# A change to a kernel

A Trainium2 kernel in raw Bass. Each change is traced through the code before it is run; then its result is given, and at the end why.

## The kernel

This version passes the check below.

~~~python
from contextlib import ExitStack
import concourse.bass as bass
from concourse import mybir
ALU = mybir.AluOpType
ACT = mybir.ActivationFunctionType
AX = mybir.AxisListType
F32 = mybir.dt.float32
F16 = mybir.dt.float16
ds = bass.ds
P = 128
EPS = 1e-5
TOPK = 2
def build(nc, x, Wq, bq, Wk, bk, Wv, bv, Wpos, Wf, bf, u, v, gamma, beta, W13, W2, Wr, peT, ident, sel, tri, out):
    B, S, D = x.shape
    H, HD = u.shape
    E, F, _ = W2.shape
    T = S // P
    GH = 4
    NG = H // GH
    N = B * NG
    U = GH * T
    FT = -(-F // P)
    FW = [min(P, F - P * f) for f in range(FT)]
    NU = B * E // N
    SCALE = 1.0 / float(D) ** 0.5
    SLOT = P // GH
    assert D == P and S == T * P and SLOT == 4 * HD and NU == 2 and E == 8 and NG == 4
    HIDDEN_AT = {0: (0, 0), 2: (0, 1), 5: (0, 2), 7: (1, 0), 10: (1, 1), 12: (1, 2)}
    DOWN_AT = {8: [(0, 0), (0, 1)], 9: [(0, 2), (0, 3)], 14: [(1, 0), (1, 1)], 15: [(1, 2), (1, 3)]}
    with ExitStack() as ctx:
        def sb(name, shape, dt=F32):
            return ctx.enter_context(nc.sbuf_tensor(name, shape, dt))
        def sem(name):
            return ctx.enter_context(nc.semaphore(name))
        scratch = nc.dram_tensor("scratch", [GH, S * (S + 1)], F32).ap()
        acc = sb("acc", [P, B, T, D])
        xnT = sb("xnT", [P, 2, B, S], F16)
        quT = sb("quT", [P, 2, B, S], F16)
        qvT = sb("qvT", [P, 2, B, S], F16)
        kT = sb("kT", [P, 2, B, S], F16)
        heads = sb("heads", [P, N, U * HD])
        vv = heads[:, :, :].bitcast(F16).rearrange("p n (c g k d) -> p n c g k d", c=T, g=GH, k=2)
        w13 = sb("w13", [P, 2, E, 2 * F], F16)
        w2 = sb("w2", [P, 2, E, FT, D], F16)
        pall = sb("pall", [P, NG, S], F16)
        idf = sb("idf", [P, P])
        selb = sb("selb", [P, 2, 2, NG, P], F16)
        cw = sb("cw", [P, B * T, E])
        wf_sb = sb("wf_sb", [P, D])
        sums = sb("sums", [P, 2, U])
        rs = sb("rs", [P, U])
        nmax = sb("nmax", [P, U])
        bdr = sb("bdr", [P, GH, T, S])
        bdw = sb("bdw", [P, 2, T, S + 1])
        qus = sb("qus", [P, S], F16)
        qvs = sb("qvs", [P, S], F16)
        ks = sb("ks", [P, S], F16)
        ps = sb("ps", [P, S], F16)
        PTh = sb("PTh", [P, 2, S], F16)
        PTl = sb("PTl", [P, 2, S], F16)
        tmp = sb("tmp", [P, U, HD])
        hb = sb("hb", [P, 2, S])
        hh = sb("hh", [P, FT, S], F16)
        hl = sb("hl", [P, FT, S], F16)
        bank = [ctx.enter_context(nc.psum_tensor(f"bank{i}", [P, 512], F32)) for i in range(8)]
        ac_ps, y_ps, bd_ps, tp_ps, x1_ps, x3_ps, misc = bank[0], bank[1], bank[2], bank[3:5], bank[5], bank[6], bank[7]
        bdr_f = bdr[:, :, :, :].rearrange("p a t s -> p (a t s)")
        xn1 = bdr_f[:, 0:2 * S].rearrange("p (r t d) -> p r t d", r=2, t=T)
        xn2 = bdr_f[:, 2 * S:4 * S].rearrange("p (r t d) -> p r t d", r=2, t=T)
        x2T = bdr_f[:, 4 * S:6 * S].rearrange("p (r s) -> p r s", r=2)
        bdw_f = bdw[:, :, :, :].rearrange("p a t s -> p (a t s)")
        wstage = bdw_f[:, 0:2 * 2 * F].rearrange("p (r f) -> p r f", r=2)
        w2stage = bdw_f[:, 4 * F:4 * F + 2 * FT * D].rearrange("p (r f d) -> p r f d", r=2, f=FT)
        Sb_f = bdr_f[:, 6 * S:8 * S]
        wq_sb, wk_sb, wv_sb, wp_sb = (Sb_f[:, i * D:(i + 1) * D] for i in range(4))
        pe_sb = Sb_f[:, 4 * D:4 * D + S]
        Pb_f = bdr_f[:, 8 * S:10 * S]
        rows = Pb_f[0:7, 0:D]
        bv_bc = Pb_f[:, D:2 * D]
        bf_bc = Pb_f[:, 2 * D:3 * D]
        cols = Pb_f[:, 3 * D:3 * D + 8]
        wr_f = Pb_f[:, 3 * D + 8:3 * D + 8 + E]
        mv1 = Pb_f[:, 3 * D + 32:3 * D + 32 + 2 * T].rearrange("p (t k) -> p t k", k=2)
        mv2 = Pb_f[:, 3 * D + 48:3 * D + 48 + 2 * T].rearrange("p (t k) -> p t k", k=2)
        st6 = Pb_f[:, 3 * D + 64:3 * D + 64 + 6 * T].rearrange("p (t k) -> p t k", k=6)
        sd1 = Pb_f[:, 3 * D + 96:3 * D + 96 + T]
        sd2 = Pb_f[:, 3 * D + 104:3 * D + 104 + T]
        rd1 = Pb_f[:, 3 * D + 112:3 * D + 112 + T]
        rd2 = Pb_f[:, 3 * D + 120:3 * D + 120 + T]
        tri_sb = Pb_f[:, 4 * D:4 * D + E * E].rearrange("p (e j) -> p e j", j=E)
        BT = B * T
        lg = Pb_f[:, 5 * D:5 * D + BT * E].rearrange("p (i e) -> p i e", e=E)
        wr_h = qus[:, 0:E]
        wr_l = qus[:, E:2 * E]
        pT_h, pT_l = qvs[:, :], ks[:, :]
        mx = hb[:, 0, 0:BT]
        den = hb[:, 0, 64:64 + BT]
        rden = hb[:, 0, 128:128 + BT]
        rank = hb[:, 1, 0:BT * E].rearrange("p (i e) -> p i e", e=E)
        cmp1 = bdr_f[:, 0:BT * E * E].rearrange("p (i e j) -> p i e j", e=E, j=E)
        cmp2 = bdw_f[:, 0:BT * E * E].rearrange("p (i e j) -> p i e j", e=E, j=E)
        aT = bdr[:, 0, 0:2, :]
        def j_ring(su, f):
            return (FT * su + f) % 2
        def v_part(b, c, k):
            return vv[:, ds(b * NG, NG), c, :, k, :] if not isinstance(b, int) else vv[:, b * NG:(b + 1) * NG, c, :, k, :]
        def v_rows(c):
            return hb[:, 0, c * D:(c + 1) * D].rearrange("p (n g d) -> p n g d", n=NG, g=GH)
        RA = 3
        LT, LL, LV = 2, 3, 4
        names = """v_hi v_lo thi ot ou c_in w_in0 w_in1 x_in w13_hi w13_lo w2_hi w2_lo
            rowsT cols_c cols_s wr_hi wr_lo p_mm p_hi p_lo p_rep p_all mask
            st ag ve sd rd nrm1 st2 ag2 ve2 sd2 rd2 nrm2 accd x1T xhi xlo x2Tm x2Tc qkv qu_hi qv_hi k_hi qu_lo qv_lo k_lo v_c lgm lgc
            route ex selq cwd
            zc qrep krep vrep qus_r ks_r qvs_r ps_r
            ac bd bdev ttr ex_d t te pv rsd oev x13 thd a_d h_d hhi hlo y accs
            met gath fT fTc fy fo""".split()
        s = {n: sem(n) for n in names}
        s_bdw = [sem("bd_written0"), sem("bd_written1")]
        s_bdr = [sem(f"bd_read{g}") for g in range(GH)]
        s_out = sem("out_written")
        s_w = [s["w_in0"], s["w_in1"]]
        NCONST = 17
        block = ctx.enter_context(nc.Block())
        def ge(eng, name, value):
            if isinstance(value, int) and value < 1:
                return
            eng.wait_ge(s[name] if isinstance(name, str) else name, value)
        def met(eng):
            eng.sem_inc(s["met"], 1)
        def hi_lo_terms(n):
            return [(0, 0), (0, 1), (1, 0), (1, 1)][:n]
        @block.sync
        def _(sp):
            sp.dma_start(acc[:, :, :, :].rearrange("p b t d -> p b (t d)"),
                         x.rearrange("b (p t) d -> p b (t d)", t=T)).then_inc(s["x_in"], 16)
            for r, a in enumerate((bq, bk, u, v, gamma, beta)):
                a1 = a.rearrange("h d -> (h d)") if len(a.shape) == 2 else a
                sp.dma_start(rows[r:r + 1, :], a1.rearrange("(a d) -> a d", a=1)).then_inc(s["c_in"], 16)
            sp.dma_start(rows[6:7, :], bq.rearrange("(a d) -> a d", a=1)).then_inc(s["c_in"], 16)
            for dst, a in ((wq_sb, Wq), (wk_sb, Wk), (wv_sb, Wv), (wp_sb, Wpos), (wf_sb[:, :], Wf), (wr_f, Wr),
                           (pe_sb, peT), (idf[:, :], ident), (selb[:, :, :, :, :], sel)):
                sp.dma_start(dst, a).then_inc(s["c_in"], 16)
            sp.dma_start(bv_bc, bv.partition_broadcast(P)).then_inc(s["c_in"], 16)
            sp.dma_start(bf_bc, bf.partition_broadcast(P)).then_inc(s["c_in"], 16)
            sp.dma_start(tri_sb.rearrange("p e j -> p (e j)"), tri.partition_broadcast(P)).then_inc(s["mask"], 16)
            for e in range(E):
                r = e % 2
                ge(sp, "w2_lo", e - 1)
                sp.dma_start(wstage[:, r, :], W13[e]).then_inc(s_w[r], 16)
                sp.dma_start(w2stage[:, r, 0:FT - 1, :],
                             W2[e, 0:(FT - 1) * P, :].rearrange("(f p) d -> p f d", p=P)).then_inc(s_w[r], 16)
                sp.dma_start(w2stage[0:FW[-1], r, FT - 1, :], W2[e, (FT - 1) * P:F, :]).then_inc(s_w[r], 16)
            def write_scores(n, g):
                ge(sp, "bdev", U * n + T * (g + 1))
                met(sp)
                if not isinstance(n, int) or n > 0:
                    ge(sp, s_bdr[g], 16 * n)
                    met(sp)
                sp.dma_start(scratch[g].rearrange("(p w) -> p w", p=P),
                             bdw[:, g % 2, :, :].rearrange("p t s -> p (t s)")).then_inc(s_bdw[g % 2], 16)
            def read_scores(n, g):
                ge(sp, s_bdw[g % 2], 16 * (2 * n + g // 2 + 1))
                met(sp)
                ge(sp, "t", U * (n - 1) + T * (g + 1))
                met(sp)
                sp.dma_start(bdr[:, g, :, :].rearrange("p t s -> p (t s)"),
                             scratch[g, S:S * (S + 1)].rearrange("(p w) -> p w", p=P)).then_inc(s_bdr[g], 16)
            ge(sp, "w2_lo", E)
            for g in range(GH):
                write_scores(0, g)
            ge(sp, "cwd", 1)
            for g in range(RA):
                read_scores(0, g)
            def body(n, last):
                for g in range(GH):
                    if g + RA < GH:
                        read_scores(n, g + RA)
                    elif not last:
                        read_scores(n + 1, g + RA - GH)
                    if not last:
                        write_scores(n + 1, g)
            body(0, False)
            with sp.Fori(1, N - 1) as n:
                body(n, False)
            body(N - 1, True)
            with sp.Fori(0, B) as b:
                sp.wait_ge(s["fo"], b + 1)
                met(sp)
                sp.dma_start(out[ds(b, 1)].rearrange("a (p t) d -> p (a t d)", t=T),
                             acc[:, ds(b, 1), :, :].rearrange("p a t d -> p (a t d)")).then_inc(s_out, 16)
            sp.wait_ge(s_out, 16 * B)
        @block.gpsimd
        def _(pool):
            for e in range(E):
                r = e % 2
                pool.wait_ge(s_w[r], 48 * (e // 2 + 1))
                pool.tensor_copy(w13[:, 0, e, :], wstage[:, r, :]).then_inc(s["w13_hi"], 1)
                pool.tensor_copy(w2[:, 0, e, 0:FT - 1, :], w2stage[:, r, 0:FT - 1, :]).then_inc(s["w2_hi"], 1)
                pool.tensor_copy(w2[0:FW[-1], 0, e, FT - 1, :], w2stage[0:FW[-1], r, FT - 1, :]).then_inc(s["w2_hi"], 1)
                pool.wait_ge(s["w13_hi"], e + 1)
                pool.tensor_tensor(w13[:, 1, e, :], wstage[:, r, :], w13[:, 0, e, :], ALU.subtract).then_inc(s["w13_lo"], 1)
                pool.wait_ge(s["w2_hi"], 2 * e + 2)
                pool.tensor_tensor(w2[:, 1, e, 0:FT - 1, :], w2stage[:, r, 0:FT - 1, :], w2[:, 0, e, 0:FT - 1, :],
                                   ALU.subtract)
                pool.wait_ge(s["w13_lo"], e + 1)
                pool.tensor_tensor(w2[0:FW[-1], 1, e, FT - 1, :], w2stage[0:FW[-1], r, FT - 1, :],
                                   w2[0:FW[-1], 0, e, FT - 1, :], ALU.subtract).then_inc(s["w2_lo"], 1)
            for b in range(B):
                pool.wait_ge(s["nrm1"], b + 1)
                pool.tensor_tensor(acc[:, b, :, :], acc[:, b, :, :],
                                   bf_bc.unsqueeze(1).broadcast_to([P, T, D]), ALU.add).then_inc(s["accd"], 1)
            pool.wait_ge(s["cwd"], 1)
            pool.memset(bdw[:, :, :, 0:1], 0.0).then_inc(s["zc"], 1)
            def copy_p(n):
                ge(pool, "p_all", NG)
                if not isinstance(n, int) or n > 0:
                    ge(pool, "bd", U * n)
                met(pool)
                pool.tensor_copy(ps[:, :], pall[:, ds(n % NG, 1), :].rearrange("p a s -> p (a s)")).then_inc(s["ps_r"], 1)
            def split_hidden(n, su, f):
                j = NU * FT * n + FT * su + f
                w = FW[f]
                ge(pool, "h_d", j + 1)
                ge(pool, "y", T * (NU * n + su))
                met(pool)
                pool.tensor_copy(hh[0:w, f, :], hb[0:w, j_ring(su, f), :]).then_inc(s["hhi"], 1)
                ge(pool, "hhi", j + 1)
                pool.tensor_tensor(hl[0:w, f, :], hb[0:w, j_ring(su, f), :], hh[0:w, f, :], ALU.subtract).then_inc(s["hlo"], 1)
            def body(n, last):
                for i in range(U):
                    if i in HIDDEN_AT:
                        split_hidden(n, *HIDDEN_AT[i])
                if not last:
                    copy_p(n + 2)
            copy_p(0)
            copy_p(1)
            body(0, False)
            with pool.Fori(1, N - 2) as n:
                body(n, False)
            body(N - 2, True)
            body(N - 1, True)
            def gather_heads(b, r):
                pool.wait_ge(s["oev"], N)
                ge(pool, "fT", b - r)
                met(pool)
                dst = (Pb_f if r else Sb_f)[:, 0:T * D].rearrange("p (t n m) -> p n t m", t=T, n=NG)
                for n in range(NG):
                    src = heads[:, ds(b * NG + n, 1), :].rearrange("p a m -> p (a m)")
                    ins = pool.tensor_copy(dst[:, n].rearrange("p t (g d) -> p t g d", d=HD),
                                           src.rearrange("p (g t d) -> p t g d", g=GH, t=T))
                ins.then_inc(s["gath"], 1)
            gather_heads(0, 0)
            gather_heads(1, 1)
            with pool.Fori(1, B // 2) as i:
                for r in range(2):
                    gather_heads(2 * i + r, r)
        @block.scalar
        def _(act):
            act.wait_ge(s["rowsT"], 1)
            act.activation(cols[:, 0:6], misc[:, 0:6], ACT.Copy).then_inc(s["cols_c"], 1)
            act.wait_ge(s["p_mm"], 1)
            act.activation(pT_h, bank[2][:, :], ACT.Copy).then_inc(s["p_hi"], 1)
            for g in range(NG):
                act.wait_ge(s["p_rep"], g + 1)
                act.activation(pall[:, g, :], bank[3 + g % 2][:, :], ACT.Copy).then_inc(s["p_all"], 1)
            act.wait_ge(s["cols_s"], 2)
            def batch(b, r):
                act.wait_ge(s["ve"], b + 1)
                act.activation(sd1, sd1, ACT.Sqrt).then_inc(s["sd"], 1)
                act.wait_ge(s["ve2"], b + 1)
                act.activation(sd2, sd2, ACT.Sqrt).then_inc(s["sd2"], 1)
                act.wait_ge(s["x1T"], b + 1)
                act.activation(xnT[:, 0, ds(b, 1), :].rearrange("p a s -> p (a s)"), bank[0][:, :],
                               ACT.Copy).then_inc(s["xhi"], 1)
                act.wait_ge(s["x2Tm"], b + 1)
                act.activation(x2T[:, r, :].rearrange("p (q t) -> p q t", t=T),
                               bank[1][:, :].rearrange("p (t q) -> p q t", t=T),
                               ACT.Identity, bias=cols[:, 5:6], scale=cols[:, 4:5]).then_inc(s["x2Tc"], 1)
                act.wait_ge(s["qkv"], 3 * b + 1)
                act.activation(quT[:, 0, ds(b, 1), :].rearrange("p a s -> p (a s)"), bank[3][:, :], ACT.Identity,
                               bias=cols[:, 6:7]).then_inc(s["qu_hi"], 1)
                act.activation(qvT[:, 0, ds(b, 1), :].rearrange("p a s -> p (a s)"), bank[3][:, :], ACT.Identity,
                               bias=cols[:, 7:8]).then_inc(s["qv_hi"], 1)
                act.wait_ge(s["qkv"], 3 * b + 2)
                act.activation(kT[:, 0, ds(b, 1), :].rearrange("p a s -> p (a s)"), bank[4][:, :], ACT.Identity,
                               bias=cols[:, 1:2]).then_inc(s["k_hi"], 1)
                for c in range(T):
                    act.wait_ge(s["v_c"], b + 1)
                    ins = act.activation(v_part(b, c, 0), v_rows(c), ACT.Copy)
                ins.then_inc(s["v_hi"], 1)
            batch(0, 0)
            batch(1, 1)
            with act.Fori(1, B // 2) as i:
                for r in range(2):
                    batch(2 * i + r, r)
            act.wait_ge(s["route"], 1)
            act.activation(lg, lg, ACT.Exp).then_inc(s["ex"], 1)
            def evac_qv(n):
                ge(act, "qrep", n + 1)
                act.activation(qvs[:, :].rearrange("p (t q) -> p t q", t=T),
                               bd_ps[:, :].rearrange("p (q t) -> p t q", t=T), ACT.Copy).then_inc(s["qvs_r"], 1)
            def evac_k(n):
                ge(act, "krep", n + 1)
                act.activation(ks[:, :], x3_ps[:, :], ACT.Copy).then_inc(s["ks_r"], 1)
            def evac_scores(n, i):
                g, t = divmod(i, T)
                if t == 0:
                    ge(act, s_bdw[g % 2], 16 * (2 * n + g // 2))
                ge(act, "bd", U * n + i + 1)
                act.activation(bdw[:, g % 2, t, 1:S + 1], bd_ps[:, :], ACT.Copy).then_inc(s["bdev"], 1)
            def softmax_exp(n, i):
                k = U * n + i
                ge(act, "ttr", k + 1)
                e = bdr[:, i // T, i % T, :]
                act.activation(e, e, ACT.Exp, bias=nmax[:, i:i + 1], scale=-1.0,
                               accum_out=sums[:, ds(n % 2, 1), i:i + 1].rearrange("p a b -> p (a b)")).then_inc(s["ex_d"], 1)
            def evac_hi(n, i):
                k = U * n + i
                ge(act, "t", k + 1)
                ge(act, "pv", k - 1)
                act.activation(PTh[:, i % 2, :], tp_ps[i % 2][:, :], ACT.Copy).then_inc(s["thi"], 1)
            def gate(n, su, f):
                j = NU * FT * n + FT * su + f
                w = FW[f]
                ge(act, "x13", j + 1)
                ge(act, "hlo", j - 1)
                act.activation(hb[0:w, j_ring(su, f), :], x1_ps[0:w, :], ACT.Tanh, scale=0.5).then_inc(s["thd"], 1)
            def body(n, first, last):
                for i in range(U):
                    if not last:
                        evac_scores(n + 1, i)
                    if i - 1 in HIDDEN_AT:
                        gate(n, *HIDDEN_AT[i - 1])
                    softmax_exp(n, i)
                    if i >= LT:
                        evac_hi(n, i - LT)
                    elif not first:
                        evac_hi(n - 1, U + i - LT)
                if not last:
                    evac_k(n + 1)
            act.wait_ge(s["zc"], 1)
            evac_qv(0)
            for i in range(U):
                evac_scores(0, i)
            evac_k(0)
            evac_qv(1)
            body(0, True, False)
            with act.Fori(1, N - 1) as n:
                evac_qv(n + 1)
                body(n, False, False)
            body(N - 1, False, True)
            for i in range(U - LT, U):
                evac_hi(N - 1, i)
            def evac_heads(b, r):
                ge(act, "fT", b + 1)
                ge(act, "fy", b - r)
                act.activation(aT[:, r, :], bank[0][:, :], ACT.Copy).then_inc(s["fTc"], 1)
            evac_heads(0, 0)
            evac_heads(1, 1)
            with act.Fori(1, B // 2) as i:
                for r in range(2):
                    evac_heads(2 * i + r, r)
        @block.tensor
        def _(pe):
            pe.wait_ge(s["c_in"], 16 * 18)
            pe.transpose(misc[:, 0:7], rows, idf[0:7, 0:7]).then_inc(s["rowsT"], 1)
            pe.matmul(bank[2][:, :], wp_sb, pe_sb, start=True, stop=True).then_inc(s["p_mm"], 1)
            pe.wait_ge(s["p_hi"], 1)
            pe.wait_ge(s["p_lo"], 1)
            for g in range(NG):
                ge(pe, "p_all", g - 1)
                for part, src in enumerate((pT_h, pT_l)):
                    mm = pe.matmul(bank[3 + g % 2][:, :], selb[:, 1, part, g, :], src, start=(part == 0), stop=(part == 1))
                mm.then_inc(s["p_rep"], 1)
            pe.wait_ge(s["p_all"], NG)
            pe.wait_ge(s["wr_lo"], 1)
            def batch(b, r):
                pe.wait_ge(s["nrm1"], b + 1)
                ge(pe, "xlo", b)
                for t in range(T):
                    mm = pe.transpose(bank[0][:, t * P:(t + 1) * P], xn1[:, r, t, :],
                                      idf[:, :])
                mm.then_inc(s["x1T"], 1)
                pe.wait_ge(s["nrm2"], b + 1)
                ge(pe, "x2Tc", b)
                for t in range(T):
                    mm = pe.transpose(bank[1][:, t * P:(t + 1) * P], xn2[:, r, t, :],
                                      idf[:, :])
                mm.then_inc(s["x2Tm"], 1)
                pe.wait_ge(s["x2Tc"], b + 1)
                xt = x2T[:, r, :]
                ge(pe, "qv_lo", b)
                pe.matmul(bank[3][:, :], wq_sb, xt, start=True, stop=True).then_inc(s["qkv"], 1)
                ge(pe, "k_lo", b)
                pe.matmul(bank[4][:, :], wk_sb, xt, start=True, stop=True).then_inc(s["qkv"], 1)
                ge(pe, "v_c", b)
                for c in range(T):
                    mm = pe.matmul(bank[5][:, c * D:(c + 1) * D],
                                   x2T[:, r, c * P:(c + 1) * P], wv_sb, start=True, stop=True)
                mm.then_inc(s["qkv"], 1)
                pe.wait_ge(s["xlo"], b + 1)
                terms = hi_lo_terms(4)
                for t in range(T):
                    for m, (a, w) in enumerate(terms):
                        mm = pe.matmul(misc[:, ds((b * T + t) * E, E)],
                                       xnT[:, a, ds(b, 1), t * P:(t + 1) * P].rearrange("p a s -> p (a s)"),
                                       wr_l if w else wr_h, start=(m == 0), stop=(m == 3))
                mm.then_inc(s["lgm"], 1)
            batch(0, 0)
            batch(1, 1)
            with pe.Fori(1, B // 2) as i:
                for r in range(2):
                    batch(2 * i + r, r)
            pe.wait_ge(s["lgc"], 1)
            pe.wait_ge(s["v_lo"], B)
            pe.wait_ge(s["k_lo"], B)
            pe.wait_ge(s["qv_lo"], B)
            pe.wait_ge(s["w2_lo"], E)
            def replicate(dst, src, pattern, n):
                for part in range(2):
                    mm = pe.matmul(dst[:, :], selb[:, pattern, part, ds(n % NG, 1), :].rearrange("p a m -> p (a m)"),
                                   src[:, part, ds(n // NG, 1), :].rearrange("p a s -> p (a s)"),
                                   start=(part == 0), stop=(part == 1))
                return mm
            def rep_qv(n):
                if not isinstance(n, int) or n > 0:
                    ge(pe, "bdev", U * n)
                replicate(bd_ps, qvT, 0, n).then_inc(s["qrep"], 1)
            def rep_qu_k(n):
                if not isinstance(n, int) or n > 0:
                    ge(pe, "h_d", NU * FT * n)
                replicate(x1_ps, quT, 0, n).then_inc(s["vrep"], 1)
                replicate(x3_ps, kT, 1, n).then_inc(s["krep"], 1)
            def position_scores(n, i):
                g, t = divmod(i, T)
                if i == 0:
                    ge(pe, "qvs_r", n + 1)
                    ge(pe, "ps_r", n + 1)
                ge(pe, "bdev", U * n + i)
                r = slice(SLOT * g, SLOT * (g + 1))
                pe.matmul(bd_ps[:, :], qvs[r, t * P:(t + 1) * P], ps[r, :], start=True, stop=True).then_inc(s["bd"], 1)
            def content_scores(n, i):
                g, t = divmod(i, T)
                if i == 0:
                    ge(pe, "qus_r", n + 1)
                    ge(pe, "ks_r", n + 1)
                ge(pe, "ttr", U * n + i)
                r = slice(SLOT * g, SLOT * (g + 1))
                pe.matmul(ac_ps[:, :], qus[r, t * P:(t + 1) * P], ks[r, :], start=True, stop=True).then_inc(s["ac"], 1)
            def transposes(n, i):
                k = U * n + i
                ge(pe, "ex_d", k + 1)
                ge(pe, "te", k - 1)
                for c in range(T):
                    mm = pe.transpose(tp_ps[i % 2][:, c * P:(c + 1) * P], bdr[:, i // T, i % T, c * P:(c + 1) * P], idf[:, :])
                mm.then_inc(s["t"], 1)
            def weighted_v(n, i):
                g, t = divmod(i, T)
                k = U * n + i
                ge(pe, "te", k + 1)
                if i == 0:
                    ge(pe, "oev", n)
                steps = [(c, pt) for c in range(T) for pt in (PTh, PTl)]
                for m, (c, pt) in enumerate(steps):
                    mm = pe.matmul(misc[:, i * 2 * HD:(i + 1) * 2 * HD], pt[:, i % 2, c * P:(c + 1) * P],
                                   vv[:, ds(n, 1), c, g, :, :].rearrange("p a k d -> p (a k d)"),
                                   start=(m == 0), stop=(m == len(steps) - 1))
                mm.then_inc(s["pv"], 1)
            def hidden(n, su, f):
                j = NU * FT * n + FT * su + f
                w = FW[f]
                ge(pe, "h_d", j)
                e, b = n // NG, NU * (n % NG) + su
                for dst, o in ((x1_ps, 0), (x3_ps, F)):
                    for m, (wp, xp) in enumerate(hi_lo_terms(3)):
                        mm = pe.matmul(dst[0:w, :],
                                       w13[:, wp, ds(e, 1), o + P * f:o + P * f + w].rearrange("p a m -> p (a m)"),
                                       xnT[:, xp, ds(b, 1), :].rearrange("p a s -> p (a s)"),
                                       start=(m == 0), stop=(m == 2))
                mm.then_inc(s["x13"], 1)
            def down(n, su, t):
                y = T * (NU * n + su) + t
                e = n // NG
                if t == 0:
                    ge(pe, "hlo", FT * (NU * n + su) + FT)
                    ge(pe, "accs", T * (NU * n + su))
                o = t * D
                steps = [(f, hp, wp) for f in range(FT) for hp, wp in hi_lo_terms(3)]
                for m, (f, hp, wp) in enumerate(steps):
                    w = FW[f]
                    h = (hl if hp else hh)[0:w, f, t * P:(t + 1) * P]
                    mm = pe.matmul(y_ps[:, o:o + D], h, w2[0:w, wp, ds(e, 1), f, :].rearrange("p a d -> p (a d)"),
                                   start=(m == 0), stop=(m == len(steps) - 1))
                mm.then_inc(s["y"], 1)
            def body(n, first, last):
                for i in range(U):
                    content_scores(n, i)
                    if not last:
                        position_scores(n + 1, i)
                    if i >= LV:
                        weighted_v(n, i - LV)
                    elif not first:
                        weighted_v(n - 1, U + i - LV)
                    if i >= LT:
                        transposes(n, i - LT)
                    elif not first:
                        transposes(n - 1, U + i - LT)
                    if i in HIDDEN_AT:
                        hidden(n, *HIDDEN_AT[i])
                    for su, t in DOWN_AT.get(i, []):
                        down(n, su, t)
                if not last:
                    rep_qu_k(n + 1)
            rep_qv(0)
            for i in range(U):
                position_scores(0, i)
            rep_qu_k(0)
            rep_qv(1)
            body(0, True, False)
            with pe.Fori(1, N - 1) as n:
                rep_qv(n + 1)
                body(n, False, False)
            body(N - 1, False, True)
            for i in range(U, U + LV):
                weighted_v(N - 1, i - LV)
                if i - LT < U:
                    transposes(N - 1, i - LT)
            pe.wait_ge(s["oev"], N)
            pe.wait_ge(s["accs"], N * NU * T)
            def project(b, r):
                pe.wait_ge(s["gath"], b + 1)
                ge(pe, "fTc", b)
                for t in range(T):
                    mm = pe.transpose(bank[0][:, t * P:(t + 1) * P], Sb_f[:, t * D:(t + 1) * D] if r == 0 else
                                      Pb_f[:, t * D:(t + 1) * D], idf[:, :])
                mm.then_inc(s["fT"], 1)
                pe.wait_ge(s["fTc"], b + 1)
                ge(pe, "fo", b)
                for t in range(T):
                    mm = pe.matmul(bank[2][:, t * D:(t + 1) * D], aT[:, r, t * P:(t + 1) * P], wf_sb[:, :],
                                   start=True, stop=True)
                mm.then_inc(s["fy"], 1)
            project(0, 0)
            project(1, 1)
            with pe.Fori(1, B // 2) as i:
                for r in range(2):
                    project(2 * i + r, r)
        @block.vector
        def _(dve):
            V = nc.vector
            dve.wait_ge(s["cols_c"], 1)
            V.tensor_tensor(cols[:, 6:7], cols[:, 0:1], cols[:, 2:3], ALU.add).then_inc(s["cols_s"], 1)
            V.tensor_tensor(cols[:, 7:8], cols[:, 0:1], cols[:, 3:4], ALU.add).then_inc(s["cols_s"], 1)
            V.tensor_copy(wr_h, wr_f).then_inc(s["wr_hi"], 1)
            dve.wait_ge(s["wr_hi"], 1)
            V.tensor_tensor(wr_l, wr_f, wr_h, ALU.subtract).then_inc(s["wr_lo"], 1)
            dve.wait_ge(s["p_hi"], 1)
            V.tensor_tensor(pT_l, bank[2][:, :], pT_h, ALU.subtract).then_inc(s["p_lo"], 1)
            dve.wait_ge(s["cols_s"], 2)
            dve.wait_ge(s["x_in"], 16)
            def norm_rows(b, src, dst, mv, sd, rd, s_st, s_ag, s_ve, s_sd, s_rd, s_nrm):
                ge(dve, s_ag, T * b)
                for t in range(T):
                    V.bn_stats(st6[:, t, :], src(t)).then_inc(s[s_st], 1)
                for t in range(T):
                    dve.wait_ge(s[s_st], T * b + t + 1)
                    met(dve)
                    V.bn_aggr(mv[:, t, :], st6[:, t, :]).then_inc(s[s_ag], 1)
                dve.wait_ge(s[s_ag], T * (b + 1))
                V.tensor_scalar(sd, mv[:, :, 1], EPS, None, ALU.add).then_inc(s[s_ve], 1)
                dve.wait_ge(s[s_sd], b + 1)
                V.reciprocal(rd, sd).then_inc(s[s_rd], 1)
                dve.wait_ge(s[s_rd], b + 1)
                for t in range(T):
                    ins = V.tensor_scalar(dst(t), src(t), mv[:, t, 0:1], rd[:, t:t + 1], ALU.subtract, ALU.mult)
                ins.then_inc(s[s_nrm], 1)
            def batch(b, ring):
                def tile_of(a, r):
                    return lambda t: a[:, r, t, :] if isinstance(r, int) else \
                        a[:, ds(r, 1), t, :].rearrange("p a d -> p (a d)")
                norm_rows(b, tile_of(acc, b), tile_of(xn1, ring), mv1, sd1, rd1, "st", "ag", "ve", "sd", "rd", "nrm1")
                dve.wait_ge(s["nrm1"], b + 1)
                norm_rows(b, tile_of(xn1, ring), tile_of(xn2, ring), mv2, sd2, rd2, "st2", "ag2", "ve2", "sd2", "rd2",
                          "nrm2")
                def low(name, dst, src, hi, bias, after, count):
                    dve.wait_ge(s[after], count)
                    one = lambda a: a[:, ds(b, 1), :].rearrange("p a s -> p (a s)")
                    if bias is None:
                        V.tensor_tensor(one(dst), src, one(hi), ALU.subtract).then_inc(s[name], 1)
                    else:
                        V.scalar_tensor_tensor(out=one(dst), in0=src, scalar=bias, in1=one(hi), op0=ALU.add,
                                               op1=ALU.subtract).then_inc(s[name], 1)
                low("xlo", xnT[:, 1], bank[0][:, :], xnT[:, 0], None, "xhi", b + 1)
                low("qu_lo", quT[:, 1], bank[3][:, :], quT[:, 0], cols[:, 6:7], "qv_hi", b + 1)
                low("qv_lo", qvT[:, 1], bank[3][:, :], qvT[:, 0], cols[:, 7:8], "qv_hi", b + 1)
                low("k_lo", kT[:, 1], bank[4][:, :], kT[:, 0], cols[:, 1:2], "k_hi", b + 1)
                dve.wait_ge(s["qkv"], 3 * b + 3)
                ge(dve, "v_lo", b)
                V.tensor_tensor(hb[:, 0, :].rearrange("p (c d) -> p c d", c=T),
                                bank[5][:, :].rearrange("p (c d) -> p c d", c=T),
                                bv_bc.unsqueeze(1).broadcast_to([P, T, D]), ALU.add).then_inc(s["v_c"], 1)
                dve.wait_ge(s["v_hi"], b + 1)
                for c in range(T):
                    ins = V.tensor_tensor(v_part(b, c, 1), v_rows(c), v_part(b, c, 0), ALU.subtract)
                ins.then_inc(s["v_lo"], 1)
            batch(0, 0)
            batch(1, 1)
            with dve.Fori(1, B // 2) as i:
                for r in range(2):
                    batch(2 * i + r, r)
            chain = [0]
            def step(ins):
                ins.then_inc(s["selq"], 1)
                chain[0] += 1
                dve.wait_ge(s["selq"], chain[0])
            dve.wait_ge(s["lgm"], B)
            dve.wait_ge(s["mask"], 16)
            V.tensor_copy(lg, misc[:, 0:BT * E].rearrange("p (i e) -> p i e", e=E)).then_inc(s["lgc"], 1)
            dve.wait_ge(s["lgc"], 1)
            step(V.tensor_reduce(mx, lg, AX.X, ALU.max))
            V.tensor_tensor(lg, lg, mx.unsqueeze(2).broadcast_to([P, BT, E]), ALU.subtract).then_inc(s["route"], 1)
            dve.wait_ge(s["ex"], 1)
            dve.wait_ge(s["w2_lo"], E)
            pj = lg.unsqueeze(2).broadcast_to([P, BT, E, E])
            pi = lg.unsqueeze(3).broadcast_to([P, BT, E, E])
            step(V.tensor_tensor(cmp1, pj, pi, ALU.is_gt))
            step(V.tensor_tensor(cmp2, pj, pi, ALU.is_equal))
            step(V.tensor_tensor(cmp2, cmp2, tri_sb.unsqueeze(1).broadcast_to([P, BT, E, E]), ALU.mult))
            step(V.tensor_tensor(cmp1, cmp1, cmp2, ALU.add))
            step(V.tensor_reduce(rank, cmp1, AX.X, ALU.add))
            step(V.tensor_scalar(rank, rank, float(TOPK), 0.5, ALU.is_lt, ALU.mult))
            step(V.tensor_tensor(rank, rank, lg, ALU.mult))
            step(V.tensor_reduce(den, rank, AX.X, ALU.add))
            step(V.tensor_scalar(den, den, 2.0, None, ALU.mult))
            step(V.reciprocal(rden, den))
            V.tensor_tensor(cw[:, :, :], rank, rden.unsqueeze(2).broadcast_to([P, BT, E]), ALU.mult).then_inc(s["cwd"], 1)
            dve.wait_ge(s["accd"], B)
            dve.wait_ge(s["cwd"], 1)
            def evac_qu(n):
                ge(dve, "vrep", n + 1)
                V.tensor_copy(qus[:, :].rearrange("p (t q) -> p t q", t=T),
                              x1_ps[:, :].rearrange("p (q t) -> p t q", t=T)).then_inc(s["qus_r"], 1)
            def add_scores(n, i):
                g, t = divmod(i, T)
                k = U * n + i
                ge(dve, "ac", k + 1)
                if t == 0:
                    ge(dve, s_bdr[g], 16 * (n + 1))
                ge(dve, "ex_d", k - U + 1) if not isinstance(n, int) or n > 0 else None
                met(dve)
                V.tensor_tensor_reduce(out=bdr[:, g, t, :], in0=ac_ps[:, :], in1=bdr[:, g, t, :],
                                       scale=-SCALE, scalar=3.0e38, op0=ALU.add, op1=ALU.min,
                                       accum_out=nmax[:, i:i + 1]).then_inc(s["ttr"], 1)
            def evac_T(n, i):
                k = U * n + i
                ge(dve, "thi", k + 1)
                ge(dve, "pv", k - 1)
                V.tensor_tensor(PTl[:, i % 2, :], tp_ps[i % 2][:, :], PTh[:, i % 2, :], ALU.subtract).then_inc(s["te"], 1)
            def evac_out(n):
                ge(dve, "pv", U * (n + 1))
                V.reciprocal(rs[:, :], sums[:, ds(n % 2, 1), :].rearrange("p a i -> p (a i)")).then_inc(s["rsd"], 1)
                ge(dve, "rsd", n + 1)
                o = misc[:, 0:U * 2 * HD].rearrange("p (i k d) -> p i k d", k=2, d=HD)
                w = rs[:, :].unsqueeze(2).broadcast_to([P, U, HD])
                out_n = heads[:, ds(n, 1), :].rearrange("p a m -> p (a m)").rearrange("p (i d) -> p i d", d=HD)
                V.tensor_copy(tmp[:, :, :], o[:, :, 1, :]).then_inc(s["ot"], 1)
                ge(dve, "ot", n + 1)
                V.tensor_tensor(tmp[:, :, :], o[:, :, 0, :], tmp[:, :, :], ALU.add).then_inc(s["ou"], 1)
                ge(dve, "ou", n + 1)
                V.tensor_tensor(out_n, tmp[:, :, :], w, ALU.mult).then_inc(s["oev"], 1)
            def hidden(n, su, f):
                j = NU * FT * n + FT * su + f
                w = FW[f]
                ge(dve, "thd", j + 1)
                h = hb[0:w, j_ring(su, f), :]
                V.scalar_tensor_tensor(out=h, in0=h, scalar=1.0, in1=x1_ps[0:w, :], op0=ALU.add,
                                       op1=ALU.mult).then_inc(s["a_d"], 1)
                ge(dve, "a_d", j + 1)
                V.tensor_tensor(h, h, x3_ps[0:w, :], ALU.mult).then_inc(s["h_d"], 1)
            def add_expert(n, su, t):
                y = T * (NU * n + su) + t
                e, b = n // NG, NU * (n % NG) + su
                ge(dve, "y", T * (NU * n + su + 1))
                ge(dve, "accs", y)
                a = acc[:, ds(b, 1), t, :].rearrange("p a d -> p (a d)")
                V.scalar_tensor_tensor(out=a, in0=y_ps[:, t * D:(t + 1) * D],
                                       scalar=cw[:, ds(b * T + t, 1), ds(e, 1)].rearrange("p a e -> p (a e)"),
                                       in1=a, op0=ALU.mult, op1=ALU.add).then_inc(s["accs"], 1)
            def body(n, first, last):
                for i in range(U + 1):
                    if i < U:
                        if i == LV and not first:
                            evac_out(n - 1)
                        add_scores(n, i)
                        if i >= LL:
                            evac_T(n, i - LL)
                        elif not first:
                            evac_T(n - 1, U + i - LL)
                    if i - 1 in HIDDEN_AT:
                        hidden(n, *HIDDEN_AT[i - 1])
                    for su, t in DOWN_AT.get(i - 1, []):
                        if t == T - 1:
                            for tt in range(T):
                                add_expert(n, su, tt)
                if not last:
                    evac_qu(n + 1)
            evac_qu(0)
            body(0, True, False)
            with dve.Fori(1, N - 1) as n:
                body(n, False, False)
            body(N - 1, False, True)
            for i in range(U - LL, U):
                evac_T(N - 1, i)
            evac_out(N - 1)
            with dve.Fori(0, B) as b:
                dve.wait_ge(s["fy"], b + 1)
                a = acc[:, ds(b, 1), :, :].rearrange("p a t d -> p (a t d)")
                V.tensor_tensor(a, a, bank[2][:, :], ALU.add).then_inc(s["fo"], 1)
_INS = ['L0_attn_x', 'L0_attn_Wq', 'L0_attn_bq', 'L0_attn_Wk', 'L0_attn_bk', 'L0_attn_Wv', 'L0_attn_bv',
        'L0_attn_Wpos', 'L0_attn_Wf', 'L0_attn_bf', 'L0_attn_u', 'L0_attn_v', 'L0_attn_gamma', 'L0_attn_beta',
        'L0_ffn_W13', 'L0_ffn_W2', 'L0_ffn_Wr']
def shape_constants(S, D, H, HD, E):
    import numpy as np
    pos = np.arange(S, dtype=np.float32)
    inv_freq = (np.float32(1.0) / np.power(np.float32(10000.0), np.arange(0.0, D, 2.0, dtype=np.float32) / np.float32(D)))
    angles = pos[:, None] * inv_freq[None, :].astype(np.float32)
    pe = np.zeros((S, D), np.float32)
    pe[:, 0::2] = np.sin(angles)
    pe[:, 1::2] = np.cos(angles)
    sel = np.zeros((H, HD, 2, 2, H // 4, 4, 4, HD), np.float16)
    for h in range(H):
        for d in range(HD):
            for pattern, parts in enumerate(((0, 0, 1, 1), (0, 1, 0, 1))):
                for copy, part in enumerate(parts):
                    sel[h, d, pattern, part, h // 4, h % 4, copy, d] = 1.0
    tri = np.tril(np.ones((E, E), np.float32), -1)
    return {
        "peT": np.ascontiguousarray(pe.T), "ident": np.eye(128, dtype=np.float32),
        "sel": sel.reshape(H * HD, 2, 2, H // 4, 128), "tri": tri.reshape(-1),
    }
def kernel(**inputs):
    import numpy as _np
    import concourse.bacc as _bacc
    from concourse import mybir as _mybir
    from concourse.bass_utils import run_bass_kernel_spmd as _run
    nc = _bacc.Bacc("TRN2", target_bir_lowering=False, num_devices=1)
    arrays, args = {}, []
    given = {n: _np.ascontiguousarray(inputs[n]) for n in _INS}
    B, S, D = given['L0_attn_x'].shape
    H, HD = given['L0_attn_u'].shape
    E = given['L0_ffn_Wr'].shape[1]
    given.update(shape_constants(S, D, H, HD, E))
    for name, a in given.items():
        arrays[f"in_{name}_dram"] = a
        args.append(nc.dram_tensor(f"in_{name}_dram", a.shape, _mybir.dt.from_np(a.dtype), kind="ExternalInput").ap())
    args.append(nc.dram_tensor("out_0_dram", (B, S, D), F32, kind="ExternalOutput").ap())
    build(nc, *args)
    r = _run(nc, [arrays], core_ids=[0])
    return r.results[0]["out_0_dram"]
~~~

## The check

Each version is built for the chip and then run in the instruction-level simulator with its race detector on. The run must end, and the outputs must be finite and agree with the reference within bounds. A version can fail by a data race, a semaphore race, a deadlock, NaN or inf, wrong values, a read of memory that it has not written, or a refusal by the build. The simulator fills memory that was never written with NaN and refuses most reads of bytes that still belong to an earlier tile.

## Change 1, to the kernel above

~~~diff
--- before.py
+++ after.py
@@ -25,8 +25,8 @@
     SCALE = 1.0 / float(D) ** 0.5
     SLOT = P // GH
     assert D == P and S == T * P and SLOT == 4 * HD and NU == 2 and E == 8 and NG == 4
-    HIDDEN_AT = {0: (0, 0), 2: (0, 1), 5: (0, 2), 7: (1, 0), 10: (1, 1), 12: (1, 2)}
-    DOWN_AT = {8: [(0, 0), (0, 1)], 9: [(0, 2), (0, 3)], 14: [(1, 0), (1, 1)], 15: [(1, 2), (1, 3)]}
+    HIDDEN_AT = {1: (0, 0), 3: (0, 1), 5: (0, 2), 7: (1, 0), 10: (1, 1), 12: (1, 2)}
+    DOWN_AT = {0: (1, (0, 1)), 1: (1, (2, 3)), 8: (0, (0, 1)), 9: (0, (2, 3))}
     with ExitStack() as ctx:
         def sb(name, shape, dt=F32):
             return ctx.enter_context(nc.sbuf_tensor(name, shape, dt))
@@ -59,6 +59,7 @@
         PTh = sb("PTh", [P, 2, S], F16)
         PTl = sb("PTl", [P, 2, S], F16)
         tmp = sb("tmp", [P, U, HD])
+        ob = sb("ob", [P, U * 2 * HD])
         hb = sb("hb", [P, 2, S])
         hh = sb("hh", [P, FT, S], F16)
         hl = sb("hl", [P, FT, S], F16)
@@ -108,7 +109,7 @@
             return hb[:, 0, c * D:(c + 1) * D].rearrange("p (n g d) -> p n g d", n=NG, g=GH)
         RA = 3
         LT, LL, LV = 2, 3, 4
-        names = """v_hi v_lo thi ot ou c_in w_in0 w_in1 x_in w13_hi w13_lo w2_hi w2_lo
+        names = """v_hi v_lo thi oc ou c_in w_in0 w_in1 x_in w13_hi w13_lo w2_hi w2_lo
             rowsT cols_c cols_s wr_hi wr_lo p_mm p_hi p_lo p_rep p_all mask
             st ag ve sd rd nrm1 st2 ag2 ve2 sd2 rd2 nrm2 accd x1T xhi xlo x2Tm x2Tc qkv qu_hi qv_hi k_hi qu_lo qv_lo k_lo v_c lgm lgc
             route ex selq cwd
@@ -212,12 +213,6 @@
                                    bf_bc.unsqueeze(1).broadcast_to([P, T, D]), ALU.add).then_inc(s["accd"], 1)
             pool.wait_ge(s["cwd"], 1)
             pool.memset(bdw[:, :, :, 0:1], 0.0).then_inc(s["zc"], 1)
-            def copy_p(n):
-                ge(pool, "p_all", NG)
-                if not isinstance(n, int) or n > 0:
-                    ge(pool, "bd", U * n)
-                met(pool)
-                pool.tensor_copy(ps[:, :], pall[:, ds(n % NG, 1), :].rearrange("p a s -> p (a s)")).then_inc(s["ps_r"], 1)
             def split_hidden(n, su, f):
                 j = NU * FT * n + FT * su + f
                 w = FW[f]
@@ -227,19 +222,24 @@
                 pool.tensor_copy(hh[0:w, f, :], hb[0:w, j_ring(su, f), :]).then_inc(s["hhi"], 1)
                 ge(pool, "hhi", j + 1)
                 pool.tensor_tensor(hl[0:w, f, :], hb[0:w, j_ring(su, f), :], hh[0:w, f, :], ALU.subtract).then_inc(s["hlo"], 1)
-            def body(n, last):
+            def norm_heads(n):
+                ge(pool, "oc", n + 1)
+                o = ob[:, :].rearrange("p (i k d) -> p i k d", k=2, d=HD)
+                pool.tensor_tensor(tmp[:, :, :], o[:, :, 0, :], o[:, :, 1, :], ALU.add).then_inc(s["ou"], 1)
+                ge(pool, "ou", n + 1)
+                out_n = heads[:, ds(n, 1), :].rearrange("p a m -> p (a m)").rearrange("p (i d) -> p i d", d=HD)
+                pool.tensor_tensor(out_n, tmp[:, :, :], rs[:, :].unsqueeze(2).broadcast_to([P, U, HD]),
+                                   ALU.mult).then_inc(s["oev"], 1)
+            def body(n, first):
                 for i in range(U):
                     if i in HIDDEN_AT:
                         split_hidden(n, *HIDDEN_AT[i])
-                if not last:
-                    copy_p(n + 2)
-            copy_p(0)
-            copy_p(1)
-            body(0, False)
-            with pool.Fori(1, N - 2) as n:
+                    if i == LV and not first:
+                        norm_heads(n - 1)
+            body(0, True)
+            with pool.Fori(1, N) as n:
                 body(n, False)
-            body(N - 2, True)
-            body(N - 1, True)
+            norm_heads(N - 1)
             def gather_heads(b, r):
                 pool.wait_ge(s["oev"], N)
                 ge(pool, "fT", b - r)
@@ -326,10 +326,14 @@
                 ge(act, "x13", j + 1)
                 ge(act, "hlo", j - 1)
                 act.activation(hb[0:w, j_ring(su, f), :], x1_ps[0:w, :], ACT.Tanh, scale=0.5).then_inc(s["thd"], 1)
-            def body(n, first, last):
+            def body(n, first, last, ahead=True):
                 for i in range(U):
                     if not last:
                         evac_scores(n + 1, i)
+                    if i == U - 1 and not last:
+                        evac_k(n + 1)
+                        if ahead:
+                            evac_qv(n + 2)
                     if i - 1 in HIDDEN_AT:
                         gate(n, *HIDDEN_AT[i - 1])
                     softmax_exp(n, i)
@@ -337,8 +341,6 @@
                         evac_hi(n, i - LT)
                     elif not first:
                         evac_hi(n - 1, U + i - LT)
-                if not last:
-                    evac_k(n + 1)
             act.wait_ge(s["zc"], 1)
             evac_qv(0)
             for i in range(U):
@@ -346,9 +348,9 @@
             evac_k(0)
             evac_qv(1)
             body(0, True, False)
-            with act.Fori(1, N - 1) as n:
-                evac_qv(n + 1)
+            with act.Fori(1, N - 2) as n:
                 body(n, False, False)
+            body(N - 2, False, False, ahead=False)
             body(N - 1, False, True)
             for i in range(U - LT, U):
                 evac_hi(N - 1, i)
@@ -460,7 +462,7 @@
                 k = U * n + i
                 ge(pe, "te", k + 1)
                 if i == 0:
-                    ge(pe, "oev", n)
+                    ge(pe, "oc", n)
                 steps = [(c, pt) for c in range(T) for pt in (PTh, PTl)]
                 for m, (c, pt) in enumerate(steps):
                     mm = pe.matmul(misc[:, i * 2 * HD:(i + 1) * 2 * HD], pt[:, i % 2, c * P:(c + 1) * P],
@@ -493,11 +495,15 @@
                     mm = pe.matmul(y_ps[:, o:o + D], h, w2[0:w, wp, ds(e, 1), f, :].rearrange("p a d -> p (a d)"),
                                    start=(m == 0), stop=(m == len(steps) - 1))
                 mm.then_inc(s["y"], 1)
-            def body(n, first, last):
+            def body(n, first, last, ahead=True):
                 for i in range(U):
                     content_scores(n, i)
                     if not last:
                         position_scores(n + 1, i)
+                    if i == U - 1 and not last:
+                        rep_qu_k(n + 1)
+                        if ahead:
+                            rep_qv(n + 2)
                     if i >= LV:
                         weighted_v(n, i - LV)
                     elif not first:
@@ -508,24 +514,26 @@
                         transposes(n - 1, U + i - LT)
                     if i in HIDDEN_AT:
                         hidden(n, *HIDDEN_AT[i])
-                    for su, t in DOWN_AT.get(i, []):
-                        down(n, su, t)
-                if not last:
-                    rep_qu_k(n + 1)
+                    su, tiles = DOWN_AT.get(i, (0, ()))
+                    for t in tiles:
+                        if not (su and first):
+                            down(n - su, su, t)
             rep_qv(0)
             for i in range(U):
                 position_scores(0, i)
             rep_qu_k(0)
             rep_qv(1)
             body(0, True, False)
-            with pe.Fori(1, N - 1) as n:
-                rep_qv(n + 1)
+            with pe.Fori(1, N - 2) as n:
                 body(n, False, False)
+            body(N - 2, False, False, ahead=False)
             body(N - 1, False, True)
             for i in range(U, U + LV):
                 weighted_v(N - 1, i - LV)
                 if i - LT < U:
                     transposes(N - 1, i - LT)
+            for t in range(T):
+                down(N - 1, 1, t)
             pe.wait_ge(s["oev"], N)
             pe.wait_ge(s["accs"], N * NU * T)
             def project(b, r):
@@ -659,16 +667,14 @@
                 V.tensor_tensor(PTl[:, i % 2, :], tp_ps[i % 2][:, :], PTh[:, i % 2, :], ALU.subtract).then_inc(s["te"], 1)
             def evac_out(n):
                 ge(dve, "pv", U * (n + 1))
-                V.reciprocal(rs[:, :], sums[:, ds(n % 2, 1), :].rearrange("p a i -> p (a i)")).then_inc(s["rsd"], 1)
-                ge(dve, "rsd", n + 1)
-                o = misc[:, 0:U * 2 * HD].rearrange("p (i k d) -> p i k d", k=2, d=HD)
-                w = rs[:, :].unsqueeze(2).broadcast_to([P, U, HD])
-                out_n = heads[:, ds(n, 1), :].rearrange("p a m -> p (a m)").rearrange("p (i d) -> p i d", d=HD)
-                V.tensor_copy(tmp[:, :, :], o[:, :, 1, :]).then_inc(s["ot"], 1)
-                ge(dve, "ot", n + 1)
-                V.tensor_tensor(tmp[:, :, :], o[:, :, 0, :], tmp[:, :, :], ALU.add).then_inc(s["ou"], 1)
-                ge(dve, "ou", n + 1)
-                V.tensor_tensor(out_n, tmp[:, :, :], w, ALU.mult).then_inc(s["oev"], 1)
+                ge(dve, "oev", n)
+                V.tensor_copy(ob[:, :], misc[:, 0:U * 2 * HD])
+                V.reciprocal(rs[:, :], sums[:, ds(n % 2, 1), :].rearrange("p a i -> p (a i)")).then_inc(s["oc"], 1)
+            def copy_p(n):
+                ge(dve, "p_all", NG)
+                if not isinstance(n, int) or n > 0:
+                    ge(dve, "bd", U * n)
+                V.tensor_copy(ps[:, :], pall[:, ds(n % NG, 1), :].rearrange("p a s -> p (a s)")).then_inc(s["ps_r"], 1)
             def hidden(n, su, f):
                 j = NU * FT * n + FT * su + f
                 w = FW[f]
@@ -682,34 +688,44 @@
                 y = T * (NU * n + su) + t
                 e, b = n // NG, NU * (n % NG) + su
                 ge(dve, "y", T * (NU * n + su + 1))
-                ge(dve, "accs", y)
+                ge(dve, "accs", T * (NU * n + su))
                 a = acc[:, ds(b, 1), t, :].rearrange("p a d -> p (a d)")
                 V.scalar_tensor_tensor(out=a, in0=y_ps[:, t * D:(t + 1) * D],
                                        scalar=cw[:, ds(b * T + t, 1), ds(e, 1)].rearrange("p a e -> p (a e)"),
                                        in1=a, op0=ALU.mult, op1=ALU.add).then_inc(s["accs"], 1)
-            def body(n, first, last):
+            def add_experts(n, i, first):
+                su, tiles = DOWN_AT.get(i, (0, ()))
+                if T - 1 in tiles and not (su and first):
+                    for t in range(T):
+                        add_expert(n - su, su, t)
+            def body(n, first, last, ahead=True):
                 for i in range(U + 1):
                     if i < U:
                         if i == LV and not first:
                             evac_out(n - 1)
                         add_scores(n, i)
+                        if i == U - 1 and not last:
+                            evac_qu(n + 1)
+                            if ahead:
+                                copy_p(n + 2)
                         if i >= LL:
                             evac_T(n, i - LL)
                         elif not first:
                             evac_T(n - 1, U + i - LL)
                     if i - 1 in HIDDEN_AT:
                         hidden(n, *HIDDEN_AT[i - 1])
-                    for su, t in DOWN_AT.get(i - 1, []):
-                        if t == T - 1:
-                            for tt in range(T):
-                                add_expert(n, su, tt)
-                if not last:
-                    evac_qu(n + 1)
+                    add_experts(n, i - 1, first)
+            copy_p(0)
             evac_qu(0)
+            copy_p(1)
             body(0, True, False)
-            with dve.Fori(1, N - 1) as n:
+            with dve.Fori(1, N - 2) as n:
                 body(n, False, False)
+            body(N - 2, False, False, ahead=False)
             body(N - 1, False, True)
+            ge(dve, "y", T * NU * N)
+            for t in range(T):
+                add_expert(N - 1, 1, t)
             for i in range(U - LL, U):
                 evac_T(N - 1, i)
             evac_out(N - 1)
~~~

### Trace

1. The hunks, in order.
- Tables: `HIDDEN_AT` moves 0→1 and 2→3. `DOWN_AT` now runs unit `su=1` at i=0 and 1 of the following step.
- New SBUF `ob`, [P, 256] fp32. Semaphore `ot` becomes `oc`.
- Pool: `copy_p` leaves; `norm_heads` arrives (`ob`, `tmp`, `rs`, `heads`; `oc`, `ou`, `oev`).
- ACT: `evac_k(n+1)` and `evac_qv(n+2)` move inside i=15 (`ks`, `qvs`, banks 6 and 2).
- PE: `weighted_v` waits on `oc`; `rep_qu_k` and `rep_qv` move inside i=15; downs are delayed, with a tail of four `down(N - 1, 1, t)`.
- DVE: `evac_out` shrinks; `copy_p` arrives; `evac_qu` moves to i=15; `accs` waits loosen; the tail gains `ge(dve, "y", T * NU * N)` and four `add_expert` calls.

2. Sizes. T=4 and S=512 give U=16; SLOT=32 gives HD=8. `b = NU * (n % NG) + su` reaches 7, so B=8 and N=32; FT=3. Does `ob` fit? Bytes per partition: acc 16384, four transposed fp16 arrays 65536, heads 16384, w2 12288, pall 4096, idf 512, selb 4096, cw 1024, wf_sb 512, sums/rs/nmax 256, bdr 32768, bdw 16416, qus/qvs/ks/ps 4096, PTh/PTl 4096, tmp 512, hb 4096, hh/hl 6144: 189216. w13 adds 64F, and `ob` adds 1024. The Trainium skill puts usable SBUF at about 208 KiB, so F up to about 350 fits. F is not printed; FT=3 allows 257 to 384. At F=341 the total is 212064. This stays open and unproven.

3. `norm_heads` operands. It reads only `ob`, `tmp` and `rs` and writes `heads`, all in SBUF; GpSimd never touches PSUM here. The DVE copy out of `misc` carries no increment, but the following reciprocal increments `oc`, and the Trainium skill calls VectorE's queue strict FIFO. Could `ob` or `rs` be overwritten early? `ge(dve, "oev", n)` in `evac_out(n)` waits for `norm_heads(n-1)` to finish. `tmp` is protected through the same chain, since `oc` n+1 follows `oev` n.

4. `misc` reuse. `weighted_v(n, 0)` at i=4 waits `oc` ≥ n, which `evac_out(n-1)` posts at DVE i=4. That needs `pv` ≥ 16n, from `weighted_v(n-1, 15)` at PE i=3, which needs `te` ≥ 16n from `evac_T(n-1, 15)` at DVE i=2. The chain goes backward in program order only, so steady steps run.

5. `sums` parity. `softmax_exp(n+2, 0)` rewrites the half read by `evac_out(n)`. It waits `ttr` from `add_scores(n+2, 0)`, which follows `evac_out(n)` on DVE by two steps minus a few slots.

6. Boundary at i=15. PE does `content_scores(n,15)`, `position_scores(n+1,15)`, then `rep_qu_k(n+1)` behind `h_d` ≥ 6(n+1). DVE's `hidden(n,1,2)` runs at loop i=13, before, so this is met. `rep_qv(n+2)` waits `bdev` ≥ 16(n+2); ACT runs `evac_scores(n+1,15)` first in its i=15. ACT then awaits `krep` and `qrep`, both posted without further ACT work. DVE's `evac_qu(n+1)` follows `add_scores(n,15)`, which awaited `ac`, so `qus` is no longer read. `copy_p(n+2)` awaits `bd` ≥ 16(n+2), so the last read of `ps` is done. Could `hidden(n+1,0,0)` overwrite x1 before `evac_qu` reads it? `content_scores(n+1,0)` earlier on PE awaits `qus_r` n+2 and `ks_r` n+2.

7. Starting trips. DVE: `copy_p(0)` needs `p_all`; `evac_qu(0)` needs `vrep` 1, after all 16 `position_scores(0, i)`; `copy_p(1)` needs `bd` 16, already posted. In body(0) the `su=1` downs are skipped on PE and DVE alike. `copy_p` runs for 2..31 through n=29, with `ahead=False` at N-2.

8. Delayed downs, middle trip n. PE at i=0 issues `down(n-1,1,0)` and 1, awaiting `hlo` 3(2n-1)+3 = 6n and `accs` 4(2n-1). Pool's last split of step n-1 gives the former and DVE's i=10 adds the latter. At i=1, `hidden(n,0,0)` then downs 2 and 3. Pool's split awaits `y` 8n, met there, so `hh` is not overwritten early. DVE at loop i=2 performs `hidden(n,0,0)` and then the four adds with `y` 8n. The inner slots resolve.

9. Tail, n=31. Where does DVE stand after body(31)? `evac_T(n, i - LL)` runs under `if i < U`, so its last call is i=15: `evac_T(31, 12)`, giving `te` = 16·31+13 = 509. The tail then runs `ge(dve, "y", T * NU * N)`, that is `y` ≥ 256, before `for i in range(U - LL, U): evac_T(N - 1, i)` supplies 13, 14 and 15.

10. PE after body(31). `y` so far: every unit but the last, 63·4 = 252. Next comes `for i in range(U, U + LV)`: i=16 does `weighted_v(31, 12)`, needing `te` ≥ 509, met, then `transposes(31, 14)`. i=17 does `weighted_v(31, 13)`, whose `ge(pe, "te", k + 1)` needs 510. Only `evac_T(31, 13)` can post that, and it lies behind DVE's wait for `y` 256. The four missing `y` increments come from `for t in range(T): down(N - 1, 1, t)`, placed after the whole weighted loop.

11. Can another engine break the cycle? `te` is incremented only in `evac_T` on DVE, and `y` only in `down` on PE. Each queue stops at its wait. ACT and Pool post neither: Pool waits in `norm_heads(31)` for `oc` 32, itself behind DVE. So PE holds at `te` 509 < 510 and DVE at `y` 252 < 256, on every schedule.

12. Weighing. No unordered access was found in the moved code. Space is tight, with F unseen, and could only turn this into a build refusal. The tail cycle is certain for a version that builds. The forecast is a deadlock at the end of the last step.

Verdict before the run: it deadlocks (chance of passing: 3 in 100).

### Result

The version deadlocked.

~~~text
DeadlockException: Deadlock detected!
simulate(): machine quiescent with 23 timeline(s) still parked — deadlock:
  Core 0: PE waits for DVE, DVE waits for PE.
  The program has branches, so an instruction said to be still to come may never run.
  Core 0: PE is stuck at I-4068 (Matmult, kernel.p
~~~

## Trying a fix

Steps 9 to 11 found this cycle: "PE waits for DVE, DVE waits for PE". The printed text is cut at I-4068, so that Matmult is likely `weighted_v(N - 1, 13)`. The repair must run the last three `evac_T` calls before DVE's wait for `y` 256.

~~~diff
--- before.py
+++ after.py
@@ -724,9 +724,9 @@
             body(N - 2, False, False, ahead=False)
             body(N - 1, False, True)
+            for i in range(U - LL, U):
+                evac_T(N - 1, i)
             ge(dve, "y", T * NU * N)
             for t in range(T):
                 add_expert(N - 1, 1, t)
-            for i in range(U - LL, U):
-                evac_T(N - 1, i)
             evac_out(N - 1)
             with dve.Fori(0, B) as b:
~~~

`evac_T` 13 to 15 raise `te` to 512, PE finishes `weighted_v` and then posts `y` 253 to 256, and the adds follow. `down` already has `hlo` 192 and `accs` 252. `evac_out` still gets `pv` 512. Counts and space are unchanged. The remaining risk is a race in the tail, such as in `norm_heads(N - 1)`, that the deadlock hid; the waits there appear complete. Chance of passing: 88 in 100.

The patched version passed the check.

The run confirms the reordering: the check ends without deadlock or race, so the feared hidden race did not show; the patched version was not run on a chip. It cures the fault and keeps the delayed downs. "The repair must run" is too strong: issuing the four `down(N - 1, 1, t)` before PE's tail loop would also break the cycle. Naming the stuck Matmult rested on left-out lines.

## Why change 1 failed

In-order queues decide the case: the work that meets a wait must not depend on anything that comes after that wait in the waiting engine's own queue. The rule comes from the code's waits and queues. In the first kernel every down was issued inside `body`, ahead of PE's tail, so DVE's `y` waits never depended on the tail `te`. A chip would hang too (not run), since the waits cannot be met on any schedule.

The trace in hindsight. Steps 9 to 11 decided it, and their counts hold. Step 5 is false in "by two steps minus a few slots": `evac_out(n)` runs at i=4 of step n+1 and `add_scores(n+2, 0)` at i=0 of step n+2, so the distance is one step minus four slots, 12 slots. The order it relied on still holds. Step 2 rested on F, which is not printed; the run reached the simulator, so the space doubt is settled in favour of fitting.

To carry over. When work is delayed past the end of a pipelined loop, line up the drain code of both engines and check that neither waits for the delayed work before issuing the leftover steps that the other's drain needs first.
